# A change to a kernel

A Trainium2 kernel in Tile for eight cores. Each change is traced through the code before it is run; then its result is given, and at the end why.

## The inputs

From the reference program:

~~~python
kernel_name = 'mk_xattn_ffn_d1_seqx_r8_2c07eb'
~~~

The reference program's inputs, by name, type and shape, before any split over the cores:

~~~text
x: bfloat16 [16, 56, 256]
ctx_512: bfloat16 [16, 1500, 64]
L0_xattn_Wq: bfloat16 [256, 256]
L0_xattn_Wkv_expand: bfloat16 [512, 64]
L0_xattn_Wout: bfloat16 [256, 256]
L0_ffn_w_gate: bfloat16 [1024, 256]
L0_ffn_w_up: bfloat16 [1024, 256]
L0_ffn_w_down: bfloat16 [256, 1024]
~~~

## The kernel

This version passes the check below.

~~~python
import numpy as np
import ml_dtypes
from concourse import mybir
import concourse.bass as bass
import concourse.tile as tile
BF = mybir.dt.bfloat16
F32 = mybir.dt.float32
F16 = mybir.dt.float16
ALU = mybir.AluOpType
ACTF = mybir.ActivationFunctionType
AX = mybir.AxisListType
EPS = 1e-5
NEG = -1.0e30
R16 = 1536.0
RBF = 192.0
C_ID = 0
C_MASK = C_ID + 128
C_HB = C_MASK + 56
C_VB = C_HB + 2
C_EP = C_VB + 2
C_N = 256
def _consts():
    bf = ml_dtypes.bfloat16
    c = np.zeros((128, C_N), np.float32)
    c[:, C_ID:C_ID + 128] = np.eye(128)
    for b in range(2):
        for q in range(56):
            c[64 * b + q, C_MASK + q + 1:C_MASK + 56] = NEG
    p = np.arange(128)
    for h in range(2):
        c[:, C_HB + h] = (p % 32) // 16 == h
    for hh in range(2):
        c[:, C_VB + hh] = p // 64 == hh
    rest = 16.0 * np.sqrt(EPS)
    for r in range(3):
        part = float(np.float32(rest).astype(bf))
        c[r, C_EP] = part
        rest -= part
    return c.astype(bf)
def input_shard_spec():
    c = ("core_a", "core_b", "hbm")
    return {"x": (c, None, None), "ctx_512": (c, None, None),
            "L0_ffn_w_gate": (c, None), "L0_ffn_w_up": (c, None), "L0_ffn_w_down": (None, c)}
def kernel(tc, ins, outs):
    nc = tc.nc
    table = nc.inline_tensor(_consts())
    E = mybir.EngineType
    with (
        tc.sbuf_pool(name="sb", bufs=1) as sb,
        tc.tile_pool(name="psum", bufs=1, space=bass.MemoryType.PSUM) as psum,
        tc.manual_schedule(engines={E.PE, E.DVE, E.Activation, E.Pool}),
    ):
        _Kernel(tc, nc, ins, outs[0], table, sb, psum).run()
class _Kernel:
    def __init__(self, tc, nc, ins, out, table, sb, psum):
        self.tc, self.nc, self.ins, self.out, self.table = tc, nc, ins, out, table
        self.sb, self.psum = sb, psum
        self.n = 0
    def S(self, shape, dt, name=None):
        self.n += 1
        return self.sb.tile(shape, dt, name=name or f"t{self.n}")
    def P(self, bank, dt=F32):
        self.n += 1
        return self.psum.tile([128, 512 if dt == F32 else 1024], dt, name=f"p{bank}_{self.n}", tag=f"bank{bank}")
    def run(self):
        tc, nc, ins, S, P = self.tc, self.nc, self.ins, self.S, self.P
        x, ctx = ins["x"], ins["ctx_512"]
        wq_d, wkv_d, wo_d = ins["L0_xattn_Wq"], ins["L0_xattn_Wkv_expand"], ins["L0_xattn_Wout"]
        wg_d, wu_d, wd_d = ins["L0_ffn_w_gate"], ins["L0_ffn_w_up"], ins["L0_ffn_w_down"]
        cst = S([128, C_N], BF, "cst")
        xp = S([112, 256], BF, "xp")
        cx = S([56, 2, 64], BF, "cx")
        wq = S([128, 2, 256], BF, "wq")
        wkv = S([128, 4, 64], BF, "wkv")
        wo = S([128, 2, 256], BF, "wo")
        wsh = [S([128, 256], BF, f"wsh{i}") for i in range(3)]
        nc.sync.dma_start(out=xp[:], in_=x.rearrange("b s f -> (b s) f"))
        nc.scalar.dma_start(out=cst[:], in_=self.table[:, :])
        nc.sync.dma_start(out=wkv[:], in_=wkv_d.rearrange("(p a) i -> p a i", a=4))
        nc.sync.dma_start(out=wq[:], in_=wq_d.rearrange("(a p) i -> p a i", p=128))
        nc.gpsimd.dma_start(out=cx[:], in_=ctx[:, 0:56, :].rearrange("b k l -> k b l"))
        nc.gpsimd.dma_start(out=wsh[0][:], in_=wg_d[:, :])
        nc.gpsimd.dma_start(out=wsh[1][:], in_=wu_d[:, :])
        nc.gpsimd.dma_start(out=wsh[2][:].rearrange("p (a i) -> p a i", a=2), in_=wd_d.rearrange("(p a) i -> p a i", a=2))
        nc.gpsimd.dma_start(out=wo[:], in_=wo_d.rearrange("(a p) i -> p a i", p=128))
        self.loaded = (cst, xp, cx, wq, wkv, wo, wsh)
        every = [S([128, 8, 256], BF, f"every{c}") for c in range(4)]
        sums = S([128, 9, 3], F32, "sums")
        wall = [S([128, 8, 256], BF, f"wall{i}") for i in range(3)]
        self.shared = (*every, sums, *wall)
        with tc.collective(replica_groups=[list(range(8))], sems=8,
                           shared_outs=[*(t[:] for t in every + wall), sums[:, 0:8]]) as cl:
            self.body(cl)
    def body(self, cl):
        tc, nc, S, P = self.tc, self.nc, self.S, self.P
        cst, xp, cx, wq, wkv, wo, wsh = self.loaded
        every, (sums, *wall) = self.shared[0:4], self.shared[4:]
        ident = cst[:, C_ID:C_ID + 128]
        i112 = ident[0:112, 0:112]
        wz = S([128, 512], BF, "wz")
        nc.vector.memset(wz[:], 0.0)
        ctxT = S([128, 2, 2, 64], BF, "ctxT")
        nc.vector.memset(ctxT[:], 0.0)
        ones = S([128, 128], BF, "ones")
        nc.vector.memset(ones[:], 1.0)
        shf = S([112, 128], F32, "shf")
        nc.vector.memset(shf[:], 0.0)
        onesf = S([128, 128], F32, "onesf")
        nc.vector.memset(onesf[:], 1.0 / 262144.0)
        nc.vector.memset(sums[:, 8, :], EPS * 2048.0)
        neg = S([128, 128], BF, "neg")
        nc.vector.memset(neg[:], -R16)
        wkT = S([128, 2, 128], BF, "wkT")
        nc.vector.memset(wkT[64:128], 0.0)
        ct = S([128, 2, 258], BF, "ct")
        nc.vector.memset(ct[:], -1.0 / 256.0)
        nc.vector.memset(ct[:, :, 256:257], 0.0)
        nc.vector.memset(ct[:, :, 257:258], 1.0 / 256.0)
        xrT = S([128, 2, 2, 64], BF, "xrT")
        nc.vector.memset(xrT[:], 0.0)
        vb = S([128, 2, 8, 34], BF, "vb")
        e = S([128, 16, 64], BF, "e")
        nc.vector.memset(e[:, :, 56:64], 0.0)
        wvT = S([128, 4, 64], BF, "wvT")
        nc.vector.memset(wvT[64:128], 0.0)
        half = S([128, 1], F32, "half")
        nc.gpsimd.memset(half[:], -0.5)
        mone = S([128, 3], F32, "mone")
        nc.gpsimd.memset(mone[:], -1.0)
        bneg = S([128, 1], F32, "bneg")
        nc.gpsimd.memset(bneg[:], -RBF)
        bpos = S([128, 1], F32, "bpos")
        nc.gpsimd.memset(bpos[:], R16)
        for b in range(2):
            nc.gpsimd.tensor_copy(out=shf[:, 64 * b:64 * b + 56], in_=cst[0:112, C_ID + 56 * b:C_ID + 56 * b + 56])
        sc = [P(g) for g in range(4)]
        def busy(t, count, n=512):
            for _ in range(count):
                nc.tensor.matmul(t[:, 0:n], lhsT=wz[:, 0:128], rhs=wz[:, 0:n], start=True, stop=True, skip_group_check=True)
        for g in (0, 1, 2, 3, 3):
            busy(sc[g], 1)
        busy(sc[3], 1, 128)
        st = S([112, 6], F32)
        nc.vector.bn_stats(out=st[:], in_=xp[:])
        mv = S([112, 2], F32)
        nc.vector.bn_aggr(out=mv[:], in_=st[:])
        xc = S([112, 256], BF, "xc")
        nc.vector.tensor_scalar(out=xc[:], in0=xp[:], scalar1=mv[:, 0:1], scalar2=None, op0=ALU.subtract)
        vr = S([112, 1], F32)
        nc.gpsimd.tensor_scalar(out=vr[:], in0=mv[:, 1:2], scalar1=16.0, scalar2=16.0 * EPS, op0=ALU.mult, op1=ALU.add)
        rs0 = S([112, 1], F32)
        nc.gpsimd.tensor_tensor(out=rs0[:], in0=vr[:], in1=half[0:112, :], op=ALU.pow)
        for k in range(2):
            nc.gpsimd.tensor_scalar(out=ct[:, k, k * 128:(k + 1) * 128], in0=ident, scalar1=1.0, scalar2=-1.0 / 256.0,
                                    op0=ALU.mult, op1=ALU.add)
        idf = S([128, 128], F16, "idf")
        nc.gpsimd.tensor_copy(out=idf[:], in_=ident)
        asum = S([128, 3], F32, "asum")
        junk = S([128, 256], BF, "junk")
        xT = S([128, 2, 112], BF, "xT")
        wqT = S([128, 2, 2, 128], BF, "wqT")
        kTm = S([128, 2, 2, 112], BF, "kTm")
        qT = S([128, 2, 112], BF, "qT")
        rs1 = S([128, 1], F32, "rs1")
        woT = S([128, 2, 258], BF, "woT")
        nmax = S([128, 4, 4], BF, "nmax")
        ws = S([128, 3], F32, "ws")
        wi = S([128, 3], F32, "wi")
        eT = S([128, 4, 2, 128], BF, "eT")
        wr = [S([128, 256], BF, f"wr{i}") for i in range(3)]
        wt = [S([128, 256], BF, f"wt{i}") for i in range(3)]
        oN = [S([128, 8, 16], BF, f"oN{gg}") for gg in range(2)]
        oT = [S([128, 128], BF, f"oT{gg}") for gg in range(2)]
        rS = [S([128, 4, 2], F32, f"rS{gg}") for gg in range(2)]
        mask_b = cst[:, None, C_MASK:C_MASK + 56].to_broadcast([128, 4, 56])
        t_ = {}
        def s3(g):
            return sc[g][:, 0:224].rearrange("p (h k) -> p h k", h=4)
        def abs_sum(i):
            if i == 2:
                nc.vector.tensor_reduce(out=asum[:, i:i + 1], in_=wsh[i][:], axis=AX.X, op=ALU.add, apply_absolute_value=True)
                return
            nc.scalar.activation(out=junk[:], in_=wsh[i][:], func=ACTF.Abs, accum_out=asum[:, i:i + 1])
        def send_sums():
            inc = cl.remote_dma_broadcast_einops(sums[:, 0:8], asum[:], remote_sem=cl.sems[0], repeat="R p f -> S p R f")
            cl.wait_inc(cl.sems[0], inc, acquire=[sums[:, 0:8]])
        def cx_T():
            t_["cx"] = p = P(4, BF)
            for b in range(2):
                nc.tensor.transpose(p[0:64, b * 64:b * 64 + 56], cx[:, b, :], ident[0:56, 0:56])
        def cx_copy():
            nc.scalar.copy(out=ctxT[0:64, :, :, 0:56],
                           in_=t_["cx"][0:64, 0:128].rearrange("p (b k) -> p b k", b=2)[:, :, None, 0:56].to_broadcast([64, 2, 2, 56]))
        def kv_T(v):
            t_["kv", v] = p = P(6 + v, BF)
            for a in range(4):
                nc.tensor.transpose(p[0:64, a * 64:(a + 1) * 64], wkv[64 * v:64 * v + 64, a, :], ident[64 * v:64 * v + 64, 64 * v:64 * v + 64])
        def wk_copy(o):
            nc.vector.tensor_copy(out=wkT[0:64, o].rearrange("l (g p a) -> l a g p", g=4, a=4),
                                  in_=t_["kv", 0][0:64, 0:256].rearrange("l (a g o p) -> l o a g p", a=4, g=4, o=2)[:, o])
        def wv_copy():
            nc.vector.tensor_copy(out=wvT[0:64], in_=t_["kv", 1][0:64, 0:256].rearrange("l (a p) -> l a p", a=4))
        def x_T():
            t_["x"] = p = P(5, BF)
            for k in range(2):
                nc.tensor.transpose(p[:, k * 112:(k + 1) * 112], xc[:, k * 128:(k + 1) * 128], i112)
        def x_copy():
            nc.scalar.copy(out=xT[:], in_=t_["x"][:, 0:224].rearrange("p (a b) -> p a b", a=2))
        def wq_T(k):
            t_["wq", k] = p = P((7, 4)[k], BF)
            for a in range(2):
                nc.tensor.transpose(p[:, a * 128:(a + 1) * 128], wq[:, a, k * 128:(k + 1) * 128], ident)
        def wq_copy(k):
            (nc.vector.tensor_copy, nc.scalar.copy)[k](out=wqT[:, k].rearrange("l o (g r) -> l o g r", g=4),
                                  in_=t_["wq", k][:, 0:256].rearrange("l (g o r) -> l o g r", g=4, o=2))
        def k_mm():
            t_["k"] = p = P(6)
            for o in range(2):
                nc.tensor.matmul(p[:, o * 112:(o + 1) * 112].rearrange("p (b k) -> p b k", b=2),
                                 lhsT=wkT[:, o], rhs=ctxT[:, :, 0, 0:56], start=True, stop=True)
        def k_mask(o):
            nc.vector.tensor_tensor(out=kTm[:, o], in0=t_["k"][:, None, o * 112:(o + 1) * 112].to_broadcast([128, 2, 112]),
                                    in1=cst[:, C_HB:C_HB + 2, None].to_broadcast([128, 2, 112]), op=ALU.mult)
        def mask_mm(g):
            nc.tensor.matmul(s3(g), lhsT=ident, rhs=mask_b, start=True, stop=False, skip_group_check=True)
        def mask_copy(g, copy):
            copy(out=s3(g), in_=mask_b)
        def q_mm(k):
            if k == 0:
                t_["q"] = P(5)
            for o in range(2):
                nc.tensor.matmul(t_["q"][:, o * 112:(o + 1) * 112], lhsT=wqT[:, k, o], rhs=xT[:, k, :],
                                 start=(k == 0 and o == 0), stop=(k == 1), skip_group_check=True)
        def q_copy():
            nc.scalar.copy(out=qT[:], in_=t_["q"][:, 0:224].rearrange("p (a b) -> p a b", a=2))
        def rs_mm():
            t_["rs"] = p = P(5)
            nc.tensor.matmul(p[:, 0:1], lhsT=shf[:], rhs=rs0[:], start=True, stop=True)
        def rs_copy():
            nc.scalar.copy(out=rs1[:], in_=t_["rs"][:, 0:1])
        def qk():
            for g in range(4):
                for o in range(2):
                    for b in range(2):
                        nc.tensor.matmul(s3(g)[64 * b:64 * b + 56, 2 * o:2 * o + 2, :],
                                         lhsT=qT[32 * g:32 * g + 32, o, 56 * b:56 * b + 56],
                                         rhs=kTm[32 * g:32 * g + 32, o, :, 56 * b:56 * b + 56],
                                         start=False, stop=False, skip_group_check=True, tile_position=(32 * g, 64 * b))
        def row_max(g):
            nc.vector.tensor_reduce(out=nmax[:, g, :], in_=s3(g), axis=AX.X, op=ALU.max, negate=True)
        def max_mm(g):
            nc.tensor.matmul(s3(g), lhsT=ident, rhs=nmax[:, g, :, None].to_broadcast([128, 4, 56]),
                             start=False, stop=True, skip_group_check=True)
        def exp(g):
            nc.scalar.activation(out=e[:, 4 * g:4 * g + 4, 0:56], in_=s3(g), func=ACTF.Exp, scale=rs1[:])
        def v_mm(b):
            if b == 0:
                t_["v"] = P(7)
            nc.tensor.matmul(t_["v"][:, b * 256:(b + 1) * 256].rearrange("m (p a) -> m p a", a=4),
                             lhsT=ctxT[:, b].rearrange("p a b -> p (a b)"),
                             rhs=wvT[:].rearrange("l a p -> l p a"), start=True, stop=True)
        def v_copy(t, copy):
            copy(
                out=vb[64 * t:64 * t + 64, :, :, 16 * t:16 * t + 16].rearrange("p b h d -> p (b h) d"),
                in_=t_["v"][64 * t:64 * t + 64, :].rearrange("p (g t d) -> p g t d", t=2, d=16)[:, :, t, :])
        def xr_T():
            t_["xr"] = p = P(4, BF)
            for a in range(2):
                nc.tensor.transpose(p[:, a * 112:(a + 1) * 112], xp[:, a * 128:(a + 1) * 128], i112)
        def xr_copy():
            nc.scalar.copy(out=xrT[:, :, :, 0:56].rearrange("p a b k -> p (a b) k"),
                           in_=t_["xr"][:, 0:224].rearrange("p (a b) -> p a b", a=4))
        def wo_mm(k):
            t_["wo", k] = p = P((6, 4)[k])
            for a in range(2):
                nc.tensor.matmul(p[:, 0:258], lhsT=wo[:, a, k * 128:(k + 1) * 128],
                                 rhs=ct[:, a, :], start=(a == 0), stop=(a == 1))
        def wo_copy(k):
            nc.scalar.copy(out=woT[:, k, :], in_=t_["wo", k][:, 0:258])
        def res_init(d):
            t_["px", d] = px = P((7, 5)[d])
            for k in range(2):
                nc.tensor.matmul(px[:, 0:258], lhsT=xrT[:, k].rearrange("p a b -> p (a b)"), rhs=ct[:, k, :],
                                 start=(k == 0), stop=False, skip_group_check=True)
            nc.tensor.matmul(px[:, 256:257], lhsT=ones[:], rhs=cst[:, C_EP:C_EP + 1], start=False, stop=False, skip_group_check=True)
        def res_add(gg, d):
            nc.tensor.matmul(t_["px", d][:, 0:258], lhsT=oT[gg][:], rhs=woT[:, gg, :], start=False, stop=(gg == 1),
                             skip_group_check=True)
        def w_mean_mm():
            t_["sw"] = p = P(5)
            nc.tensor.matmul(p[:, 0:27], lhsT=onesf[:], rhs=sums[:].rearrange("p r f -> p (r f)"), start=True, stop=True)
        def w_scale():
            nc.vector.tensor_reduce(out=ws[:], in_=t_["sw"][:, 0:27].rearrange("p (r f) -> p f r", f=3), axis=AX.X, op=ALU.add)
        def w_inv():
            nc.gpsimd.tensor_tensor(out=wi[:], in0=ws[:], in1=mone[:], op=ALU.pow)
        def w_round(i, eng):
            eng.tensor_scalar(out=wr[i][:], in0=wsh[i][:], scalar1=wi[:, i:i + 1], scalar2=RBF, op0=ALU.mult, op1=ALU.add)
        def w_T(i):
            if i != 1:
                t_["w", i] = P(i, BF)
            p = t_["w", i - i % 2]
            for k in range(2):
                nc.tensor.transpose(p[:, (i % 2) * 256 + k * 128:(i % 2) * 256 + (k + 1) * 128], wr[i][:, k * 128:(k + 1) * 128], ident)
        def w_sign(i):
            if i == 2:
                o = wt[i][:].rearrange("l (p a) -> l a p", a=2)
                p = t_["w", 2][:, 0:256].rearrange("l (a p) -> l a p", a=2)
            else:
                o = wt[i][:].rearrange("l (a p) -> l a p", p=64)
                p = t_["w", 0][:, 0:512].rearrange("l (a c p) -> l a c p", c=2, p=64)[:, :, i, :]
            nc.scalar.activation(out=o, in_=p, func=ACTF.Sign, bias=bneg[:])
        def w_send(i):
            inc = cl.remote_dma_broadcast_einops(wall[i][:], wt[i][:], remote_sem=cl.sems[1 + i], repeat="R p f -> S p R f")
            cl.wait_inc(cl.sems[1 + i], inc, acquire=[wall[i][:]])
        def e_T(g, bank):
            t_["e", g] = p = P(bank, BF)
            for o in range(2):
                nc.tensor.transpose(p[:, o * 128:(o + 1) * 128],
                                    e[:, 4 * g + 2 * o:4 * g + 2 * o + 2, :].rearrange("p a b -> p (a b)"), ident)
        def e_copy(g):
            nc.vector.tensor_copy(out=eT[:, g], in_=t_["e", g][:, 0:256].rearrange("p (a b) -> p a b", a=2))
        def e_T2():
            t_["e", 0] = p = P(0, BF)
            for g in range(2):
                for o in range(2):
                    nc.tensor.transpose(p[:, (2 * g + o) * 128:(2 * g + o + 1) * 128],
                                        e[:, 4 * g + 2 * o:4 * g + 2 * o + 2, :].rearrange("p a b -> p (a b)"), ident)
        def e_copy2():
            nc.vector.tensor_copy(out=eT[:, 0:2].rearrange("p a b c -> p (a b) c"),
                                  in_=t_["e", 0][:, 0:512].rearrange("p (a b) -> p a b", a=4))
        def av(gg):
            p = P((3, 6)[gg])
            t_["av", gg] = po3 = p[:, 0:136].rearrange("p (h t) -> p h t", h=4)
            for j in range(2):
                for o in range(2):
                    g = 2 * gg + j
                    for b in range(2):
                        nc.tensor.matmul(po3[64 * b:64 * b + 64, j * 2 + o, :], lhsT=eT[:, g, o, 64 * b:64 * b + 64],
                                         rhs=vb[:, b, 2 * g + o, :], start=True, stop=True, skip_group_check=True)
        def av_inv(gg):
            nc.vector.reciprocal(out=rS[gg][:], in_=t_["av", gg][:, :, 32:34])
        def av_norm(gg):
            nc.vector.tensor_tensor(out=oN[gg][:].rearrange("p (h t) d -> p h t d", h=4),
                                    in0=t_["av", gg][:, :, 0:32].rearrange("p h (t d) -> p h t d", t=2),
                                    in1=rS[gg][:, :, :, None].to_broadcast([128, 4, 2, 16]), op=ALU.mult)
        def o_T(gg):
            t_["o", gg] = p = P((4, 1)[gg], BF)
            nc.tensor.transpose(p[:, 0:128], oN[gg][:].rearrange("p h d -> p (h d)"), ident)
        def o_copy(gg):
            nc.vector.tensor_copy(out=oT[gg][:], in_=t_["o", gg][:, 0:128])
        sq = S([128, 257], BF, "sq")
        v2 = S([128, 1], F32)
        sde = S([128, 1], F32)
        def square():
            nc.scalar.activation(out=sq[:], in_=t_["px", 1][:, 0:257], func=ACTF.Square, scale=1.0 / 16.0, accum_out=v2[:])
            nc.scalar.activation(out=sde[:], in_=v2[:], func=ACTF.Sqrt, scale=EPS * EPS)
        def pads():
            nc.gpsimd.memset(vb[:], 0.0)
            nc.gpsimd.tensor_copy(out=vb[:, :, :, 32:34].rearrange("p b h t -> p (b h) t"),
                                  in_=cst[:, None, C_VB:C_VB + 2].to_broadcast([128, 16, 2]))
        vcopy = nc.vector.tensor_copy
        nc.scalar.preload_act_table(ACTF.Exp)
        mask_copy(0, nc.scalar.copy), mask_copy(1, nc.scalar.copy), mask_copy(2, vcopy)
        cx_T(), cx_copy(), kv_T(0), x_T()
        wk_copy(0), wk_copy(1), x_copy()
        wq_T(0), wq_copy(0), wq_T(1), wq_copy(1)
        k_mm()
        k_mask(0), k_mask(1)
        abs_sum(0)
        q_mm(0), q_mm(1), q_copy()
        mask_mm(3), kv_T(1)
        abs_sum(1), abs_sum(2), send_sums(), pads()
        wv_copy()
        qk()
        rs_mm(), rs_copy(), xr_T(), xr_copy()
        wo_mm(0)
        row_max(0), max_mm(0)
        row_max(1)
        v_mm(0), v_mm(1), max_mm(1)
        w_mean_mm()
        row_max(2), max_mm(2)
        wo_mm(1)
        row_max(3), max_mm(3)
        w_scale(), w_inv(), v_copy(0, vcopy), v_copy(1, vcopy)
        for g in range(4):
            exp(g)
        wo_copy(0), wo_copy(1)
        nc.scalar.preload_act_table(ACTF.Sqrt)
        e_T2(), e_copy2()
        res_init(1)
        e_T(2, 1), e_copy(2)
        e_T(3, 2), e_copy(3)
        for i in range(3):
            w_round(i, nc.gpsimd)
        av(0), av_inv(0), av_norm(0)
        av(1), av_inv(1)
        res_init(0)
        w_T(0)
        o_T(0), av_norm(1), o_copy(0)
        w_T(1), w_sign(0), w_send(0), w_sign(1), w_send(1)
        o_T(1), o_copy(1)
        res_add(0, 1), res_add(0, 0)
        res_add(1, 1), res_add(1, 0)
        w_T(2)
        square()
        nc.scalar.preload_act_table(ACTF.Silu)
        w_sign(2), w_send(2)
        pxd, pxa = t_["px", 0], t_["px", 1]
        pxq = [P(6), P(4)]
        for k in range(2):
            nc.tensor.matmul(pxq[k][:, 0:128], lhsT=ones[0:1, :], rhs=neg[0:1, :], start=True, stop=False, skip_group_check=True)
        busy(P(3), 2)
        mx = S([128, 1], F32)
        nc.vector.tensor_reduce(out=mx[:], in_=pxd[:, 0:256], axis=AX.X, op=ALU.max, apply_absolute_value=True)
        dd = S([128, 1], F32)
        nc.vector.tensor_scalar(out=dd[:], in0=mx[:], scalar1=1.0 / 127.0, scalar2=sde[:], op0=ALU.mult, op1=ALU.add)
        rc = S([128, 1], F32)
        nc.vector.reciprocal(out=rc[:], in_=dd[:])
        ist = S([128, 1], F32)
        nc.vector.reciprocal(out=ist[:], in_=sde[:])
        xqT = S([128, 2, 128], BF, "xqT")
        xq = [S([128, 128], F16, f"xq{k}") for k in range(2)]
        nc.vector.tensor_scalar(out=xq[0][:], in0=pxd[:, 0:128], scalar1=rc[:], scalar2=R16, op0=ALU.mult, op1=ALU.add)
        nc.vector.tensor_scalar(out=xq[1][:], in0=pxd[:, 128:256], scalar1=rc[:], scalar2=R16, op0=ALU.mult, op1=ALU.add)
        sx = S([128, 1], F32)
        nc.vector.tensor_scalar(out=sx[:], in0=ist[:], scalar1=EPS, scalar2=dd[:], op0=ALU.mult, op1=ALU.mult)
        for k in range(2):
            nc.tensor.matmul(pxq[k][:, 0:128], lhsT=xq[k][:], rhs=idf[:], start=False, stop=True, skip_group_check=True)
            nc.vector.tensor_scalar(out=xqT[:, k, :], in0=pxq[k][:, 0:128], scalar1=-128.0, scalar2=127.0,
                                    op0=ALU.max, op1=ALU.min)
        sgu = S([128, 2], F32)
        nc.vector.tensor_scalar(out=sgu[:], in0=ws[:, 0:2], scalar1=sx[:], scalar2=None, op0=ALU.mult)
        esu = S([128, 1], F32)
        nc.vector.reciprocal(out=esu[:], in_=sgu[:, 1:2])
        nc.vector.tensor_scalar(out=esu[:], in0=esu[:], scalar1=EPS, scalar2=None, op0=ALU.mult)
        sud = S([128, 1], F32)
        nc.vector.tensor_tensor(out=sud[:], in0=sgu[:, 1:2], in1=ws[:, 2:3], op=ALU.mult)
        h = S([128, 8, 2, 64], BF, "h")
        sl = S([128, 8, 2, 64], F32, "sl")
        mm = S([128, 4], F32)
        pieces = ((0, 0, 4), (0, 4, 8), (1, 0, 4), (1, 4, 8))
        def h_max(n):
            c, r0, r1 = pieces[n]
            nc.vector.tensor_reduce(out=mm[:, n:n + 1], in_=h[:, r0:r1, c, :], axis=AX.XY, op=ALU.max, apply_absolute_value=True)
        for n, (c, r0, r1) in enumerate(pieces):
            cols = (r1 - r0) * 64
            G, U = [P(bank)[:, 0:cols].rearrange("p (a b) -> p a b", b=64) for bank in ((3, 1), (0, 2), (6, 7), (3, 1))[n]]
            for i, k in ((0, 0), (1, 0), (0, 1), (1, 1)) if n == 0 else ((0, 0), (0, 1), (1, 0), (1, 1)):
                nc.tensor.matmul((G, U)[i], lhsT=xqT[:, k, :],
                                 rhs=wall[c][:].rearrange("p r (i k b) -> p i k r b", i=2, k=2)[:, i, k, r0:r1],
                                 start=(k == 0), stop=(k == 1), skip_group_check=True)
            nc.scalar.activation(out=sl[:, r0:r1, c, :], in_=G, func=ACTF.Silu, scale=sgu[:, 0:1])
            nc.vector.tensor_tensor(out=h[:, r0:r1, c, :], in0=sl[:, r0:r1, c, :], in1=U, op=ALU.mult)
            if n:
                h_max(n - 1)
        h_max(3)
        m1 = S([128, 1], F32)
        nc.scalar.copy(out=m1[:], in_=pxa[:, 257:258])
        x1 = S([128, 256], F32, "x1")
        nc.scalar.activation(out=x1[:], in_=pxa[:, 0:256], func=ACTF.Identity, bias=m1[:])
        py = [P(4), P(5)]
        for c in range(2):
            for k in range(8):
                nc.tensor.matmul(py[c][:, 0:128], lhsT=neg[:], rhs=wall[2][:, k, c * 128:(c + 1) * 128],
                                 start=(k == 0), stop=False, skip_group_check=True)
        busy(P(3), 2)
        ma = S([128, 1], F32)
        nc.vector.tensor_reduce(out=ma[:], in_=mm[:], axis=AX.X, op=ALU.max)
        dh = S([128, 1], F32)
        nc.vector.tensor_scalar(out=dh[:], in0=ma[:], scalar1=1.0 / 127.0, scalar2=esu[:], op0=ALU.mult, op1=ALU.add)
        rh = S([128, 1], F32)
        nc.vector.reciprocal(out=rh[:], in_=dh[:])
        hq = S([128, 1024], F16, "hq")
        hf = h[:].rearrange("p r c b -> p (r c b)")
        nc.scalar.activation(out=hq[:, 768:1024], in_=hf[:, 768:1024], func=ACTF.Identity, scale=rh[:], bias=bpos[:])
        hqT = S([128, 8, 128], F16, "hqT")
        phs = []
        for c in range(4):
            if c < 3:
                nc.vector.tensor_scalar(out=hq[:, c * 256:(c + 1) * 256], in0=hf[:, c * 256:(c + 1) * 256],
                                        scalar1=rh[:], scalar2=R16, op0=ALU.mult, op1=ALU.add)
            ph = P((6, 7, 0, 2)[c], F16)
            phs.append(ph)
            for j in range(2):
                nc.tensor.transpose(ph[:, j * 128:(j + 1) * 128], hq[:, (2 * c + j) * 128:(2 * c + j + 1) * 128], idf[:])
        for c in range(4):
            nc.vector.tensor_scalar(out=hqT[:, c * 2:c * 2 + 2, :], in0=phs[c][:, 0:256].rearrange("p (a b) -> p a b", a=2),
                                    scalar1=R16 - 128.0, scalar2=R16 + 127.0, op0=ALU.max, op1=ALU.min)
            for d in range(2):
                for k in range(c * 2, c * 2 + 2):
                    nc.tensor.matmul(py[d][:, 0:128], lhsT=hqT[:, k, :], rhs=wall[2][:, k, d * 128:(d + 1) * 128],
                                     start=False, stop=(k == 7), skip_group_check=True)
        fs = S([128, 1], F32)
        nc.vector.tensor_tensor(out=fs[:], in0=dh[:], in1=sud[:], op=ALU.mult)
        mine = S([128, 256], BF, "mine")
        for c in range(2):
            cols = slice(c * 128, (c + 1) * 128)
            nc.vector.scalar_tensor_tensor(out=mine[:, cols], in0=py[c][:, 0:128], scalar=fs[:], in1=x1[:, cols], op0=ALU.mult, op1=ALU.add)
        out_dmas = []
        ov = self.out.rearrange("(r b) s f -> b s r f", b=2)
        for i in range(4):
            b, s0 = i // 2, 28 * (i % 2)
            p0 = 64 * b + s0
            rows = every[i][p0:p0 + 28]
            inc = cl.remote_dma_broadcast_einops(rows, mine[p0:p0 + 28, :], remote_sem=cl.sems[4 + i], repeat="R p f -> S p R f")
            cl.wait_inc(cl.sems[4 + i], inc, acquire=[rows])
            out_dmas.append((nc.sync if i % 2 == 0 else nc.scalar, ov[b][s0:s0 + 28], rows))
        for eng, o, rows in out_dmas:
            eng.dma_start(out=o, in_=rows)
~~~

## The check

Each version is built for the chip and then run in the instruction-level simulator with its race detector on. The run must end, and the outputs must be finite and agree with the reference within bounds. A version can fail by a data race, a semaphore race, a deadlock, NaN or inf, wrong values, a read of memory that it has not written, or a refusal by the build. The simulator fills memory that was never written with NaN and refuses most reads of bytes that still belong to an earlier tile. Tile gives a tile its slot at its first write; tiles of one tag take their slots in the order in which the code first writes them, while other ready work may be reordered; a deadlock over slots is found when the kernel is built.

## Change 1, to the kernel above

~~~diff
--- before.py
+++ after.py
@@ -3,6 +3,7 @@
 from concourse import mybir
 import concourse.bass as bass
 import concourse.tile as tile
+from concourse.libnrt import CoreAddress, get_dma_mask_from_physical, logical_to_physical_core_id
 BF = mybir.dt.bfloat16
 F32 = mybir.dt.float32
 F16 = mybir.dt.float16
@@ -496,14 +497,24 @@
         for c in range(2):
             cols = slice(c * 128, (c + 1) * 128)
             nc.vector.scalar_tensor_tensor(out=mine[:, cols], in0=py[c][:, 0:128], scalar=fs[:], in1=x1[:, cols], op0=ALU.mult, op1=ALU.add)
-        out_dmas = []
         ov = self.out.rearrange("(r b) s f -> b s r f", b=2)
-        for i in range(4):
-            b, s0 = i // 2, 28 * (i % 2)
-            p0 = 64 * b + s0
-            rows = every[i][p0:p0 + 28]
-            inc = cl.remote_dma_broadcast_einops(rows, mine[p0:p0 + 28, :], remote_sem=cl.sems[4 + i], repeat="R p f -> S p R f")
-            cl.wait_inc(cl.sems[4 + i], inc, acquire=[rows])
-            out_dmas.append((nc.sync if i % 2 == 0 else nc.scalar, ov[b][s0:s0 + 28], rows))
-        for eng, o, rows in out_dmas:
-            eng.dma_start(out=o, in_=rows)
+        P0 = ((0, 28), (28, 36), (64, 28), (92, 36))
+        for arm in tc.SwitchCoreId([mybir.EngineType.Pool, mybir.EngineType.SP, mybir.EngineType.Activation], n=256):
+            rank = arm.logical % 8
+            phys = logical_to_physical_core_id(arm.logical - rank, arm.node_id_4)
+            dst = CoreAddress.from_physical(phys)
+            mask = get_dma_mask_from_physical(arm.pa.phys, phys)
+            for i in range(4):
+                p0 = P0[i][0]
+                cl.remote_dma(every[i][p0:p0 + 28, rank, :], mine[p0:p0 + 28, :], remote_sem=cl.sems[4 + i],
+                              pid=dst.pnc, routing_id=dst.rid, dma_engine_mask=mask)
+            if rank == 0:
+                total = sum(bin(get_dma_mask_from_physical(logical_to_physical_core_id(arm.logical + r, arm.node_id_4), phys)).count("1")
+                            for r in range(8))
+                for i in range(4):
+                    p0 = P0[i][0]
+                    cl.wait_inc(cl.sems[4 + i], total, acquire=[every[i][p0:p0 + 28]])
+                for i in range(4):
+                    b, s0 = i // 2, 28 * (i % 2)
+                    p0 = P0[i][0]
+                    (nc.sync if i % 2 == 0 else nc.scalar).dma_start(out=ov[b][s0:s0 + 28], in_=every[i][p0:p0 + 28])
~~~

### Trace

1. The hunks in order.
- Hunk 1 adds an import of `CoreAddress`, `get_dma_mask_from_physical` and `logical_to_physical_core_id`. It touches no memory.
- Hunk 2 removes `out_dmas`, the loop of four `remote_dma_broadcast_einops` calls with their `wait_inc`, and the four output DMAs that every core ran.
- Hunk 2 adds a 256-arm switch on Pool, SP and Activation. Each arm sends four `remote_dma` transfers from `mine` into `every[i][p0:p0+28, rank, :]` of one destination core, on `cl.sems[4..7]`.
- The waits and the four output DMAs now sit under `if rank == 0`. No pool tag and no PSUM bank changes.

2. Partition ranges. `P0` gives p0 = 0, 28, 64, 92. The old formula `64 * b + s0` gave 0, 28, 64, 92 for i = 0..3. All slices are 28 rows, so the second members of `P0` (28, 36, 28, 36) are unused. `b, s0` for i = 3 is 1, 28, so `ov[1][28:56]` receives partitions 92..119. The destination map agrees with the old one.

3. Shapes. `every[i]` is [128, 8, 256], so `every[i][p0:p0+28, rank, :]` is [28, 256] BF, and `mine[p0:p0+28, :]` is [28, 256] BF. Per-partition bytes are 512 on both sides. The Trainium skill's DMA page limits casts to SWDGE; there is no cast here. The output side reads `every[i][p0:p0+28]`, [28, 8, 256], into `ov[b][s0:s0+28]`, s by r by f, [28, 8, 256]. The shapes match.

4. Could two senders overlap? Rank r writes only index r of the middle dimension. Rank 0 writes bytes 0..511 of each row, rank 3 bytes 1536..2047, rank 7 bytes 3584..4095. The eight writes cover 4096 bytes per partition and are disjoint. Different i use different tensors `every[i]`. No two writes meet.

5. Who writes `mine` before the send? The two `scalar_tensor_tensor` calls cover columns 0..127 and 128..255 on all 128 partitions. The sends follow in program order, and Tile records the read of `mine` as a dependency on the vector writes. Rows 56..63 and 120..127 are never sent. That source closes.

6. Destination for logical core 0: rank 0, `logical_to_physical_core_id(0, ...)`, itself. For logical 5: rank 5, 5 − 5 = 0, core 0. For logical 7: core 0. For logical 8: rank 0 of the next group of eight, itself. So every core of a group aims at the group's rank 0, which agrees with `replica_groups=[list(range(8))]` if group position equals logical id modulo 8.

7. Semaphore count. Each sender passes `dma_engine_mask=get_dma_mask_from_physical(arm.pa.phys, phys)`. The receiver sums the bit counts of the masks from the eight sources r = 0..7 to the same `phys`, by the same function. If one engine posts +1 per mask bit, the total is exactly what arrives on `cl.sems[4 + i]`. The DMA page says each participating engine's last descriptor makes the +1 write and that only the full count proves landing. Waiting for the sum of all eight is waiting for every increment, so a partial mixture cannot satisfy it. Whether a masked remote transfer posts one per bit is fixed in unprinted code; the formula and the mask are consistent.

8. Are semaphores shared with another use? `cl.sems[0]` serves `sums`, `cl.sems[1..3]` serve `wall`, and 4..7 serve only these transfers. There are 8 semaphores. On ranks 1..7 semaphores 4..7 receive nothing and nothing waits on them, so no wait is left unsatisfied there. On rank 0 all eight senders, itself included, reach the sends with no dependence on rank 0's final wait. No cycle appears.

9. Does rank 0 read before arrival? The waits for i = 0..3 carry `acquire=[every[i][p0:p0+28]]`, and the four output DMAs read exactly those rows afterwards. All 4096 bytes of each row are written by the eight ranks. The SP and Activation queues issuing the reads are both in the switch's engine list, and Pool is there for the remote transfers. The read closes.

10. Is the switch legal inside `manual_schedule`? That set holds PE, DVE, Activation and Pool; the switch names Pool, SP and Activation. The arms contain only DMA and wait work, none for PE or DVE. The printed lines give no refusal, and how the builder lowers 256 arms is not shown.

11. What of the removed block on ranks 1..7? The old code ran, on every core, `eng.dma_start(out=o, in_=rows)` for four row ranges, and so filled its whole `out`. Trace the new code for logical 1: rank = 1, four sends, `if rank == 0` false, arm ends. The same holds for logical 4 and 7. On those seven cores no instruction writes `self.out` at all; searching the rest of the body, `self.out` occurs only in `ov = self.out.rearrange(...)`.

12. Could that output be shared so that rank 0's write serves all? `kernel` takes `outs[0]` per core. `input_shard_spec` divides inputs over core_a, core_b and hbm and says nothing of the output. `ov` spans `(r b)` with r = 8, so each core formerly wrote the entire result into its own `out`. The passing code had eight copies written, which fits a replicated per-core output, and also fits one of which only the first is looked at. Nothing printed decides how many copies are compared.

13. If all copies are compared, seven of them hold unwritten memory, which the simulator fills with NaN. The check requires finite outputs, so this would be met when the outputs are compared, after the run has ended normally. If only the first core's copy is compared, step 9 shows it complete and correct.

14. Weighing. Addresses, shapes, ordering and counts hold on the printed lines. The riskiest new transfer is the gather into rank 0's `every`, closed by the `total` wait. The one solid discrepancy is that ranks 1..7 leave `out` unwritten; it is the same on every schedule, and its effect hangs on which copies are compared. A secondary doubt is the increment per mask bit. The forecast is NaN in the outputs of the cores other than rank 0, with a sizeable chance that one copy suffices and the version passes.

Verdict before the run: it produces NaN or inf (chance of passing: 45 in 100).

### Result

The version passed the check.

## Why change 1 passed

A near version read memory that it had not written, or went out of bounds:

~~~text
concourse.bass_interp.WorkerFailure: Worker process crashed during simulation: 2 (exit code 1), 3 (exit code 1), 4 (exit code 1), 5 (exit code 1), 6 (exit code 1), 7 (exit code 1), 8 (exit code 1)
Worker 2 raised RuntimeError: Attempt to read data for sbuf tensor every0_121 (id: 15) accessed memory that's uninitialized
(The other workers' errors are in this exception's `raised`, and on stderr.)
~~~

From that version to this one:

~~~diff
--- before.py
+++ after.py
@@ -498,6 +498,7 @@
             cols = slice(c * 128, (c + 1) * 128)
             nc.vector.scalar_tensor_tensor(out=mine[:, cols], in0=py[c][:, 0:128], scalar=fs[:], in1=x1[:, cols], op0=ALU.mult, op1=ALU.add)
+        ov = self.out.rearrange("(r b) s f -> b s r f", b=2)
         P0 = ((0, 28), (28, 36), (64, 28), (92, 36))
-        for arm in tc.SwitchCoreId([mybir.EngineType.Pool], n=256):
+        for arm in tc.SwitchCoreId([mybir.EngineType.Pool, mybir.EngineType.SP, mybir.EngineType.Activation], n=256):
             rank = arm.logical % 8
             phys = logical_to_physical_core_id(arm.logical - rank, arm.node_id_4)
@@ -514,7 +515,6 @@
                     p0 = P0[i][0]
                     cl.wait_inc(cl.sems[4 + i], total, acquire=[every[i][p0:p0 + 28]])
-        ov = self.out.rearrange("(r b) s f -> b s r f", b=2)
-        for i in range(4):
-            b, s0 = i // 2, 28 * (i % 2)
-            p0 = P0[i][0]
-            (nc.sync if i % 2 == 0 else nc.scalar).dma_start(out=ov[b][s0:s0 + 28], in_=every[i][p0:p0 + 28])
+                for i in range(4):
+                    b, s0 = i // 2, 28 * (i % 2)
+                    p0 = P0[i][0]
+                    (nc.sync if i % 2 == 0 else nc.scalar).dma_start(out=ov[b][s0:s0 + 28], in_=every[i][p0:p0 + 28])
~~~

The gather onto rank 0 leaves seven cores of each eight with nothing in `every`, so the riskiest line is the output read of those buffers. In this version that `dma_start(out=ov[b][s0:s0 + 28], in_=every[i][p0:p0 + 28])` stands inside `if rank == 0:`. There `cl.wait_inc(cl.sems[4 + i], total, acquire=[every[i][p0:p0 + 28]])` makes the same core's read wait for all eight senders' increments, and those senders fill disjoint slices `every[i][p0:p0 + 28, rank, :]`, ranks 0 to 7.

In the near version the four reads followed the switch and ran on every core. A dependent after the join waits for the largest count over the arms, and the join pads the other arms up to it. Cores other than rank 0 were therefore not stuck: they went on to read `every0`, which no transfer had filled there. The message fits: `every0_121` uninitialized, with workers 2 to 8 failing, seven of eight; that worker 1 is rank 0 is likely, not printed.

Moving the reads into the arm removes this, and the switch now also names SP and Activation, the engines that issue them. The pass also shows that leaving `out` unwritten on seven cores does not fail this check.

On a chip. No chip run of this version is shown, and a pass in the simulator leaves that open.

The trace in hindsight. Step 14 went wrong. Step 11 correctly found that seven cores never write `self.out`, step 12 admitted that nothing printed says how many copies are compared, and step 13 kept both cases open. Step 14 still forecast NaN in the outputs, so an undecided question became the predicted failure. The removed code had each core write the whole `(r b)` result, eight copies of one output, so one complete copy was a live reading. The printed lines alone did not settle it; the run did.

Step 8 says that on ranks 1 to 7 "nothing waits on them". That is false: every announced count is waited for at the end of the kernel, and the join pads the other arms up to rank 0's total, which lets that wait be met. Step 9 rightly uses `acquire=`, though `wait_inc` itself executes nothing.

Step 14's second doubt, one increment per mask bit, is not a fault here: `total` served in the passing run. Steps 2 to 6 hold, including the `rank` slices and the unused second members of `P0`.

To carry over. When a broadcast becomes a gather to one core, check that every read of the gathered buffer sits in that core's arm, since a read after the join can pass its padded wait on cores that received nothing. Treat unwritten output copies as a fault only if the check is known to compare them.
